# A change to a kernel

A Trainium2 kernel in raw Bass. Each change is traced through the code before it is run; then its result is given, and at the end why.

## The inputs

From the reference program:

~~~python
kernel_name = 'mk_vit_tower_d2_tok_img768_r4_ed369b'
~~~

The reference program's inputs, by name, type and shape:

~~~text
x: float32 [64, 224, 224, 3]
L0_tok_W: float32 [3840, 192]
L0_tok_b: float32 [192]
L0_attn_w_qkv: float32 [192, 576]
L0_attn_w_out: float32 [192, 192]
L0_ffn_qkv_w: float32 [192, 2304]
L0_ffn_qkv_b: float32 [2304]
L0_ffn_q_norm_w: float32 [64]
L0_ffn_q_norm_b: float32 [64]
L0_ffn_k_norm_w: float32 [64]
L0_ffn_k_norm_b: float32 [64]
L0_ffn_wg_w: float32 [192, 10]
L0_ffn_wg0_w: float32 [192, 2]
L0_ffn_wg1_w: float32 [192, 2]
L0_ffn_proj_w: float32 [768, 192]
L0_ffn_proj_b: float32 [192]
L1_attn_w_qkv: float32 [576, 192]
L1_attn_b_qkv: float32 [576]
L1_attn_w_proj: float32 [192, 192]
L1_attn_b_proj: float32 [192]
L1_ffn_w_fc_sh: float32 [192, 192]
L1_ffn_w_proj_sh: float32 [192, 192]
L1_ffn_w1: float32 [8, 192, 192]
L1_ffn_w2: float32 [8, 192, 192]
L1_ffn_router_w: float32 [8, 192]
L1_ffn_balance_bias: float32 [8]
~~~

## The kernel

This version passes the check below. Parts that the changes do not touch are left out, as marked.

~~~python
from contextlib import ExitStack
import concourse.bass as bass
from concourse import mybir
F32 = mybir.dt.float32
F32R = mybir.dt.float32r
U32 = mybir.dt.uint32
ALU = mybir.AluOpType
# ... lines 8 to 14 stand in the diff
IMS = 2
TT = IMS * TOK
NT = TT // HALF
NH = 12
EPS = 1e-5
GRID = 14
KC = 6
CLASSES = [("mid", "mid"), ("first", "mid"), ("last", "mid"), ("mid", "first"), ("mid", "last"),
           ("first", "first"), ("first", "last"), ("last", "first"), ("last", "last")]
# ... lines 24 to 29 left out
MOE_M = 14
# ... lines 31 to 56 left out
        self.sem, self.per = sem, per
    def wait(self, e, it, k=None):
        e.wait_ge(self.sem, it * self.per + (self.per if k is None else k))
class Banks:
    def __init__(self, banks, filled, stages):
        self.banks, self.filled = banks, filled
        self.first, self.readers = {}, []
# ... lines 64 to 67 left out
    def claim(self, pe, it, stage, k):
        n = self.first[stage] + k
        if n >= len(self.banks):
            signal, count = self.readers[n - len(self.banks)]
            signal.wait(pe, it, count)
        return self.banks[n % len(self.banks)]
    def fill(self, ins):
        ins.then_inc(self.filled, 1)
    def wait(self, e, it, stage, k):
        e.wait_ge(self.filled, it * self.total + self.first[stage] + k + 1)
        return self.banks[(self.first[stage] + k) % len(self.banks)]
def setup_and_patches(nc, a, w, h0):
    with ExitStack() as ctx:
        def sb(name, shape, dt=F32):
            return ctx.enter_context(nc.sbuf_tensor(name, shape, dt))
        def sem(name):
            return ctx.enter_context(nc.semaphore(name))
# ... lines 85 to 102 left out
        ps = [ctx.enter_context(nc.psum_tensor(f"ps_tok{i}", [128, 512], F32)) for i in range(2)]
# ... lines 104 to 145 left out
        def _(sp):
# ... lines 147 to 150 left out
            for dst, name in ((blockmean, "blockmean"), (qkb_in, "qkb"), (sel_in, "sel"), (w["ident"], "ident"),
# ... lines 152 to 154 left out
                sp.dma_start(dst[:, :], a[name]).then_inc(const_in, 16)
# ... lines 156 to 175 left out
        def _(pool):
# ... lines 177 to 186 left out
            def class_weights(c):
# ... lines 188 to 193 left out
                for k in range(1, 5):
                    for p0, p1, k0, k1 in crop_rows(c, k):
                        pool.wait_ge(summed, n)
                        nc.gpsimd.tensor_tensor(weff[p0:p1, k0:k1, :], weff[p0:p1, k0:k1, :],
                                                wtok[p0:p1, k, k0:k1, :], ALU.add).then_inc(summed, 1)
                        n += 1
                pool.wait_ge(weff_h, c + 1)
                nc.gpsimd.tensor_tensor(weffL[:, c % 2, :, :], weff[:, :, :],
                                        w32(weffH[:, c % 2, :, :]), ALU.subtract).then_inc(weff_l, 1)
# ... lines 203 to 206 left out
            for i, (kind, c0, c1) in enumerate(blocks):
                pool.wait_ge(split_h, i + 1)
                if kind == "cols":
                    n = c1 - c0
                    nc.gpsimd.tensor_tensor(w["Al"][:, c0:c1], stage[:, i % 2, 0, 0:n],
                                            w32(w["A"][:, c0:c1]), ALU.subtract).then_inc(split_l, 1)
                    pool.wait_ge(split_l, 2 * i + 1)
                    nc.gpsimd.tensor_tensor(w["B"][64:128, c0:c1], stage[64:128, i % 2, 1, 0:n],
                                            w32(w["B"][64:128, c0:c1]), ALU.subtract).then_inc(split_l, 1)
                else:
                    n = (c1 - c0) * D
                    nc.gpsimd.tensor_tensor(w["Kl"][:, c0 * D:c1 * D], stage[:, i % 2, 0, 0:n],
                                            w32(w["Kh"][:, c0 * D:c1 * D]), ALU.subtract).then_inc(split_l, 2)
# ... lines 220 to 224 left out
        def _(act):
            def weights_h(c):
# ... lines 227 to 229 left out
                nc.scalar.copy(weffH[:, c % 2, :, :], weff[:, :, :]).then_inc(weff_h, 1)
            def pixels_h(t, u):
# ... lines 232 to 235 left out
                nc.scalar.copy(pxH[:, u % 2, :], px[:, u, :]).then_inc(px_h, 1)
            weights_h(0)
            for i, (kind, c0, c1) in enumerate(blocks):
# ... lines 239 to 246 left out
                if kind == "cols":
                    nc.scalar.copy(w["A"][:, c0:c1], stage[:, i % 2, 0, 0:n])
                    nc.scalar.copy(w["B"][:, c0:c1], stage[:, i % 2, 1, 0:n]).then_inc(split_h, 1)
                else:
                    nc.scalar.copy(w["Kh"][:, c0 * D:c1 * D], stage[:, i % 2, 0, 0:n * D]).then_inc(split_h, 1)
# ... lines 252 to 254 left out
        def _(dve):
            n = 0
            for i in range(len(blocks)):
                if is_qk[i]:
# ... lines 259 to 261 left out
                    nc.vector.tensor_reduce(headsum[:, :, :], part, AX.X, ALU.add).then_inc(centred, 1)
                    dve.wait_ge(centred, n + 1)
                    nc.vector.tensor_scalar(headsum[:, :, :], headsum[:, :, :], 1.0 / 64, None,
                                            ALU.mult).then_inc(centred, 1)
                    dve.wait_ge(centred, n + 2)
                    nc.vector.tensor_tensor(part, part, headsum[:, :, :].unsqueeze(3).to_broadcast([128, 2, 12, 64]),
                                            ALU.subtract).then_inc(centred, 1)
# ... lines 269 to 273 left out
            nc.vector.tensor_tensor(w["f0qkb"][:, :], qkb_in[:, :], ps_mean[:, 0:12], ALU.subtract).then_inc(small, 1)
            def tile(t, u):
                dve.wait_ge(px_h, t + 1)
                nc.vector.tensor_tensor(pxL[:, u % 2, :], px[:, u, :], w32(pxH[:, u % 2, :]),
                                        ALU.subtract).then_inc(px_l, 1)
                dve.wait_ge(tok_ps, t + 1)
                since(dve, tok_out[u % 2], 8 * t - 8 * (u % 2))
                nc.vector.tensor_tensor(tok[:, u % 2, :], ps[u % 2][:, 0:D], tokb[:, :], ALU.add).then_inc(tok_sb, 1)
# ... lines 282 to 303 left out
def layers(nc, a, w, h0, out):
    with ExitStack() as ctx:
        def sb(name, shape, dt=F32):
            return ctx.enter_context(nc.sbuf_tensor(name, shape, dt))
        def sem(name):
            return ctx.enter_context(nc.semaphore(name))
# ... lines 310 to 327 left out
        P = 6
        work = sb("work", [128, P, TT])
        probs = work[0:HALF, :, :]
        qc = work
        mx = sb("mx", [HALF, NT, 66])
        m16 = qs[:, 8:10, :]
        rh = sb("rh", [128, 3, TT], F32R)
        rl = sb("rl", [128, 3, TT], F32R)
# ... lines 336 to 342 stand in the diff
        gmax = sb("gmax", [HALF, NT, 3])
        gsum = sb("gsum", [HALF, NT, 3])
        top8 = sb("top8", [HALF, NT, 8])
        idx8 = sb("idx8", [HALF, NT, 8], U32)
        idxf = sb("idxf", [HALF, NT, 8])
        hot = sb("hot", [HALF, NT, 10])
# ... lines 349 to 351 left out
        banks = [ctx.enter_context(nc.psum_tensor(f"ps{i}", [128, 512], F32)) for i in range(8)]
# ... lines 353 to 357 left out
        subs = ("a0", "f0", "a1", "f1")
# ... lines 359 to 363 left out
        xl = {s: signal(s + "_xl", 2) for s in subs}
        resid = {"a0": signal("a0_resid", 4), "f0": signal("f0_resid", 8), "a1": signal("a1_resid", 4),
# ... lines 366 to 386 left out
        row64 = signal("row64", 2)
        a1_bias = signal("a1_bias", 3)
        h_bias = signal("h_bias", 4)
        f_v = signal("f_v", 12)
        f_gate = signal("f_gate", 28)
        f_gexp = signal("f_gexp", 1)
        f_row = signal("f_row", 4)
        f_qc = signal("f_qc", 12)
        f_sq = signal("f_sq", 12)
        f_squ = signal("f_squ", 10)
        f_dev = signal("f_dev", 2)
        f_rs = signal("f_rs", 2)
        f_rsr = signal("f_rsr", 4)
        f_t = signal("f_t", 12)
        f_u = signal("f_u", 12)
        f_h = signal("f_h", 36)
        f_l = signal("f_l", 24)
        f_max = signal("f_max", 24)
        f_nm = signal("f_nm", 2)
        f_exp = signal("f_exp", 24)
        f_den = signal("f_den", 12)
        f_quot = signal("f_quot", 12)
        f_on = signal("f_on", 6)
# ... lines 410 to 415 left out
        m_c = signal("m_c", MOE_M)
        m_hid = signal("m_hid", MOE_M)
# ... lines 418 to 420 left out
        ident, eye, sel, sumcol = w["ident"], w["eye"], w["sel"], w["sumcol"]
        NREADY = 9
        def attention_fills(s):
            fills = [(s + "_x", 2, xl[s], after(0))]
            for m in range(2):
                if s == "a0":
                    fills += [(f"a0_q{m}", 1, q_l[s], after(2 * m + 1)), (f"a0_k{m}", 1, k_l[s], after(m))]
                else:
                    fills += [(f"a1_q{m}", 1, rope_b, after(2 * m)), (f"a1_k{m}", 1, rope_b, after(2 * m + 1))]
            fills += [(s + "_v", 2, va_in[s], after(0))]
            for stage, n in S1_S2:
                if stage == "S1":
                    fills += [(f"{s}_S1{n}", 4, maxes[s], after(4 * n))]
                elif stage == "mx":
                    fills += [(f"{s}_mx{n}", 1, nm[s], after(n))]
# ... lines 436 to 459 stand in the diff
        C = Banks(banks[4:], sem("c_filled"), c_fills)
        def tok(t):
            return slice(HALF * t, HALF * t + HALF)
        def img(im):
            return slice(TOK * im, TOK * im + TOK)
        def images(tile):
            return tile.rearrange("p (i t) -> p i t", i=IMS)
        def turn(table):
            return table[0:96, :].unsqueeze(1).to_broadcast([96, IMS, TOK])
        block = ctx.enter_context(nc.Block())
        @block.sync
        def _(sp):
# ... lines 472 to 477 left out
            def body(it, more):
                if more:
                    resid["a0"].wait(sp, it)
                    load(it + 1)
                resid["f1"].wait(sp, it)
# ... lines 483 to 488 left out
            sp.wait_ge(h_out, 16 * STEPS)
        @block.gpsimd
        def _(pool):
# ... lines 492 to 497 left out
            def rstd_of_tokens(it, s):
                stats[s].wait(pool, it)
                nc.gpsimd.tensor_tensor(vareps[:, :], bnmv[:, :, 1], eps[:, :].to_broadcast([HALF, NT]), ALU.add).then_inc(vare[s].sem, 1)
                vare[s].wait(pool, it)
                nc.gpsimd.tensor_tensor(rstd[:, :], vareps[:, :], mhalf[:, :].to_broadcast([HALF, NT]), ALU.pow).then_inc(rstds[s].sem, 1)
            def low(out_, full, high):
                return nc.gpsimd.tensor_tensor(out_, full, w32(high), ALU.subtract)
            def ones_beside_values(it, s):
                for t in range(NT):
                    ins = nc.gpsimd.memset(va[:, t, :, :, 16:32], 1.0)
                ins.then_inc(ones[s].sem, 1)
            def outputs(it, s):
                for g in range(3):
                    quot[s].wait(pool, it, g + 1)
                    if s == "a1":
                        nc.gpsimd.tensor_tensor(sc[:, g, :], sc[:, g, :], w["a1vb"][:, g:g + 1]
                                                .to_broadcast([128, TT]), ALU.add).then_inc(a1_bias.sem, 1)
                    on_h[s].wait(pool, it, g + 1)
                    low(rl[:, g, :], sc[:, g, :], rh[:, g, :]).then_inc(on_l[s].sem, 1)
            def body(it):
# ... lines 518 to 520 left out
                on_l["a0"].wait(pool, it)
                pool.sem_inc(held_pool, 1)
                nc.gpsimd.memset(w32(qs[64:65, 0:10, :]), 0.0).then_inc(row64.sem, 1)
                nc.gpsimd.memset(w32(ks[64:65, 0:4, :]), 1.0).then_inc(row64.sem, 1)
                row64.wait(pool, it)
                rstd_of_tokens(it, "f0")
# ... lines 527 to 545 stand in the diff
                        low(rl[:, i, :], sc[:, i, :], rh[:, i, :]).then_inc(f_onl.sem, 1)
                rstd_of_tokens(it, "a1")
                ones_beside_values(it, "a1")
                for i in range(4):
                    rope_s.wait(pool, it, i + 1)
                    nc.gpsimd.tensor_tensor(images(sa[0:96, i % 3, :]), images(sa[0:96, i % 3, :]), turn(w["cos"]),
                                            ALU.mult).then_inc(rope_c.sem, 1)
                    if i % 2:
                        k_h["a1"].wait(pool, it, i // 2 + 1)
                        low(k16[:, 1, i // 2, :], sc[0:96, i % 3, :], k16[:, 0, i // 2, :]).then_inc(k_l["a1"].sem, 1)
# ... lines 556 to 564 stand in the diff
                body(it)
        @block.scalar
        def _(act):
            def copy(out_, in_, scale=1.0):
                return nc.scalar.activation(out_, in_, ACT.Copy, scale=scale)
            def turned(it, s):
                for k, x in enumerate((xA, xB)):
                    bank = S.wait(act, it, s + "_x", k)
                    copy(x[:, 0, :], bank[:, 0:TT]).then_inc(xh[s].sem, 1)
            def attention(it, s, scale):
                def values_in():
                    for k in range(2):
                        bank = S.wait(act, it, s + "_v", k)
                        for x in range(2):
                            ins = copy(va[:, 2 * k + x, :, :, 0:16],
                                       bank[0:HALF, D * x:D * x + D].rearrange("p (a b d) -> p a b d", a=6, d=16))
                        ins.then_inc(va_in[s].sem, 1)
                def high(i, full):
                    if i % 2:
                        copy(k16[:, 0, i // 2, :], full).then_inc(k_h[s].sem, 1)
                    else:
                        for odd in range(2):
                            nc.scalar.activation(q16[:, 0, i // 2, odd, :], full, ACT.Identity,
                                                 scale=w["parity"][:, odd:odd + 1]).then_inc(q_h[s].sem, 1)
# ... lines 589 to 593 left out
                else:
                    def with_bias(i):
                        bank = S.wait(act, it, "a1_" + "qk"[i % 2] + str(i // 2), 0)
                        nc.scalar.activation(sa[0:96, i % 3, :], bank[0:96, 0:TT], ACT.Identity,
                                             bias=w["a1qkb"][:, 2 * (i % 2) + i // 2:2 * (i % 2) + i // 2 + 1]
# ... lines 599 to 608 left out
                def minus_max(t):
                    bank = S.wait(act, it, f"{s}_mx{t}", 0)
                    copy(m16[0:66, t, :], bank[0:66, 0:TT], scale=-1.0).then_inc(nm[s].sem, 1)
                def outputs_h(g):
# ... lines 613 to 616 left out
                    copy(rh[:, g, :], sc[:, g, :]).then_inc(on_h[s].sem, 1)
                for n in range(24):
# ... lines 619 to 621 left out
                    if n >= P:
                        b = (n - P) // 4
                        if b % 2:
                            C.wait(act, it, s + "_pv", b // 2)
                        else:
                            pvs[s].wait(act, it, b // 2 + 1)
                    ins = nc.scalar.activation(probs[:, n % P, :], bank[0:HALF, 0:TT], ACT.Exp, scale=scale)
                    ins.then_inc(exps[s].sem, 1)
                    if n in (15, 23):
                        outputs_h(n // 8 - 1)
                outputs_h(2)
            def body(it):
# ... lines 634 to 667 stand in the diff
                        bank = S.wait(act, it, f"f0_S2{s}", n)
                        if n >= P:
                            C.wait(act, it, f"f0_pv{s}", (n - P) // 2)
                        nc.scalar.activation(probs[:, n % P, :], bank[0:HALF, 0:TT], ACT.Exp, scale=0.125
# ... lines 672 to 677 stand in the diff
                turned(it, "a1")
                attention(it, "a1", 16.0 ** -0.5)
                turned(it, "f1")
                bank = S.wait(act, it, "f1_r", 0)
                nc.scalar.activation(lg[:, :, 0:8], bank[0:HALF, 0:NT * 8].rearrange("p (t e) -> p t e", e=8),
                                     ACT.Exp, scale=-1.0).then_inc(m_exp.sem, 1)
                bank = S.wait(act, it, "f1_c", 0)
                copy(rowH[0:28, :], bank[0:28, 0:TT]).then_inc(m_row.sem, 1)
                def relu(m):
                    bank_ = S.wait(act, it, f"f1_h{m}", 0)
                    if m >= 3:
                        m_hid.wait(act, it, m - 2)
                    nc.scalar.activation(sa[:, m % 3, :], bank_[:, 0:TT], ACT.Relu).then_inc(m_relu.sem, 1)
                relu(0)
                for m in range(MOE_M):
                    if m + 1 < MOE_M:
                        relu(m + 1)
                    m_hid.wait(act, it, m + 1)
                    if m >= 3:
                        m_used.wait(act, it, m - 2)
                    copy(rh[:, m % 3, :], sc[:, m % 3, :]).then_inc(m_h.sem, 1)
# ... lines 699 to 701 left out
        def _(dve):
            tt = nc.vector.tensor_tensor
# ... lines 704 to 707 left out
            def normalise(it, s, src):
# ... lines 709 to 715 left out
                for t in range(NT):
                    for d0, s0, n in ((0, 0, D), (D, 128, 256 - D)):
                        nc.vector.tensor_scalar(xn[:, t, d0:d0 + n], src[:, t, s0:s0 + n], bnmv[:, t, 0:1],
                                                rstd[:, t:t + 1], ALU.subtract, ALU.mult).then_inc(normed[s].sem, 1)
                for k, x in enumerate((xA, xB)):
                    bank = S.wait(dve, it, s + "_x", k)
                    xh[s].wait(dve, it, k + 1)
                    low(x[:, 1, :], bank[:, 0:TT], x[:, 0, :]).then_inc(xl[s].sem, 1)
# ... lines 724 to 726 left out
            def add_up(it, s, stage, src, n0=0):
                for t in range(NT):
                    bank = C.wait(dve, it, stage, t)
                    tt(h[:, t, :], src[:, t, :], bank[0:HALF, 0:D], ALU.add).then_inc(resid[s].sem, 1)
            def attention(it, s):
# ... lines 732 to 744 left out
                else:
                    swap = [(i // 16) * 16 + (i + 8) % 16 for i in range(32)]
                    def shuffled(i):
                        rope_b.wait(dve, it, i + 1)
                        hold(dve)
                        nc.vector.stream_shuffle(sc[0:96, i % 3, :], sa[0:96, i % 3, :], swap).then_inc(rope_s.sem, 1)
                    shuffled(0)
                    for i in range(4):
                        tile = sc[0:96, i % 3, :]
                        rope_s.wait(dve, it, i + 1)
                        tt(images(tile), images(tile), turn(w["sin"]), ALU.mult).then_inc(rope_p.sem, 1)
# ... lines 756 to 759 left out
                        tt(tile, sa[0:96, i % 3, :], tile, ALU.add).then_inc(rope_u.sem, 1)
# ... lines 761 to 768 left out
                to_all = [16 + i % 16 for i in range(32)]
                for g in range(3):
                    bank = C.wait(dve, it, s + "_pv", g)
                    hold(dve)
                    nc.vector.stream_shuffle(sa[:, g, :], bank[:, 0:TT], to_all).then_inc(dens[s].sem, 1)
                    dens[s].wait(dve, it, 2 * g + 1)
# ... lines 775 to 782 stand in the diff
                    if last:
                        f_gate.wait(dve, it, n[0])
# ... lines 785 to 796 stand in the diff
                step(nc.vector.reciprocal(gsum[:, :, :], gsum[:, :, :]))
                step(tt(lg[:, :, 0:10], lg[:, :, 0:10], gsum[:, :, 0:1].to_broadcast([HALF, NT, 10]),
                        ALU.mult), False)
                step(tt(pairs, pairs, gsum[:, :, 1:3].unsqueeze(3).to_broadcast([HALF, NT, 2, 2]), ALU.mult),
                     alone=True)
                top_two(step, lg, 10)
                step(tt(hot[:, :, :], hot[:, :, :], lg[:, :, 0:10], ALU.mult))
                step(nc.vector.tensor_reduce(gsum[:, :, 0], hot[:, :, :], AX.X, ALU.add))
                step(nc.vector.tensor_scalar(gsum[:, :, 0], gsum[:, :, 0], 2.0 ** -23, None, ALU.max))
                step(nc.vector.reciprocal(gsum[:, :, 0], gsum[:, :, 0]))
                step(tt(hot[:, :, :], hot[:, :, :], gsum[:, :, 0:1].to_broadcast([HALF, NT, 10]), ALU.mult))
                step(nc.vector.scalar_tensor_tensor(gm[:, :, 2:12], hot[:, :, :], 4.0,
                                                    lg[:, :, 11:12].to_broadcast([HALF, NT, 10]),
                                                    ALU.mult, ALU.mult), False)
                step(nc.vector.scalar_tensor_tensor(gm[:, :, 0:2], lg[:, :, 12:14], 4.0,
                                                    lg[:, :, 10:11].to_broadcast([HALF, NT, 2]),
                                                    ALU.mult, ALU.mult), False)
                assert n[0] == f_gate.per, n
# ... lines 815 to 825 left out
            def router(it):
                n = [0]
                def step(ins, last=True, alone=False):
                    n[0] += 1
                    ins.then_inc(m_gate.sem, 1)
                    if last:
                        m_gate.wait(dve, it, n[0])
                    if alone:
                        hold(dve)
# ... lines 835 to 837 left out
                step(nc.vector.reciprocal(score, score))
                step(tt(hot[:, :, 0:8], score, w["bal"][:, :].unsqueeze(1).to_broadcast([HALF, NT, 8]), ALU.add),
                     alone=True)
                top_two(step, hot, 8)
                step(tt(hot[:, :, 0:8], hot[:, :, 0:8], score, ALU.mult))
                step(nc.vector.tensor_reduce(gsum[:, :, 0], hot[:, :, 0:8], AX.X, ALU.add))
                step(nc.vector.tensor_scalar(gsum[:, :, 0], gsum[:, :, 0], 1e-20, None, ALU.add))
                step(nc.vector.reciprocal(gsum[:, :, 0], gsum[:, :, 0]))
                step(tt(hot[:, :, 0:8], hot[:, :, 0:8], gsum[:, :, 0:1].to_broadcast([HALF, NT, 8]), ALU.mult))
                step(nc.vector.tensor_copy(cm[:, :, 0:24].rearrange("p t (e r) -> p t e r", r=3),
                                           hot[:, :, 0:8].unsqueeze(3).to_broadcast([HALF, NT, 8, 3])), False)
                assert n[0] == m_gate.per, n
            def body(it):
                dve.wait_ge(h_in, 32 * it + 32)
                normalise(it, "a0", hin)
                attention(it, "a0")
                dve.wait_ge(h_out, 16 * it)
# ... lines 855 to 874 stand in the diff
                    for hd in range(6):
                        x, i = hd % 2, hd // 2
                        bank = C.wait(dve, it, f"f0_pv{s}", hd)
                        r, other = slice(64 * x, 64 * x + 64), slice(64 - 64 * x, 128 - 64 * x)
                        nc.vector.reciprocal(sa[r, i, :], bank[other, 0:TT]).then_inc(f_den.sem, 1)
                        f_den.wait(dve, it, 6 * s + hd + 1)
                        tt(sc[r, i, :], bank[r, 0:TT], sa[r, i, :], ALU.mult).then_inc(f_quot.sem, 1)
                    bank = S.wait(dve, it, f"f0_g{s}", 0)
                    f_row.wait(dve, it, 2 * s + 1)
                    low(rowH[64:76, :], bank[0:12, 0:TT], rowH[0:12, :]).then_inc(f_row.sem, 1)
                    f_quot.wait(dve, it, 6 * s + 6)
                    for i in range(3):
                        bank = S.wait(dve, it, f"f0_gb{s}", i)
                        nc.vector.scalar_tensor_tensor(sc[:, i, :], sc[:, i, :], w["f0vb"][:, 3 * s + i:3 * s + i + 1],
# ... lines 889 to 897 stand in the diff
                add_up(it, "a1", "a1_out", h)
                resid["a1"].wait(dve, it)
                normalise(it, "f1", h)
                router(it)
                bank = S.wait(dve, it, "f1_c", 0)
                m_row.wait(dve, it, 1)
                low(rowH[64:92, :], bank[0:28, 0:TT], rowH[0:28, :]).then_inc(m_row.sem, 1)
                for m in range(MOE_M):
                    bank = S.wait(dve, it, f"f1_cb{m}", 0)
                    m_relu.wait(dve, it, m + 1)
# ... lines 908 to 913 stand in the diff
                body(it)
        @block.tensor
        def _(pe):
            def mm(out_, lhs, rhs, first, last):
                return nc.tensor.matmul(out_, lhs, rhs, start=first, stop=last, skip_group_check=True)
            def features(out_, c0, n=128):
                c = slice(c0, c0 + n)
                mm(out_, w["A"][:, c], xA[:, 0, :], True, False)
                mm(out_, w["A"][:, c], xA[:, 1, :], False, False)
                mm(out_, w["Al"][:, c], xA[:, 0, :], False, False)
                mm(out_, w["B"][:, c], xB[:, 0, :], False, False)
                return mm(out_, w["B"][:, c], xB[:, 1, :], False, True)
            def rows(out_, t, c0, n):
                c = slice(c0, c0 + n)
                mm(out_, xA[:, 0, tok(t)], w["A"][:, c], True, False)
                mm(out_, xA[:, 0, tok(t)], w["Al"][:, c], False, False)
# ... lines 930 to 956 left out
            def attention(it, s, c_qk, c_v, group):
                turn_tokens(it, s)
                xl[s].wait(pe, it)
# ... lines 960 to 968 left out
                def largest_of(n):
# ... lines 970 to 972 left out
                    for i in range(4):
                        odd, im = i // 2, i % 2
# ... lines 975 to 983 left out
                def scores(b):
                    g, im = b // 2, b % 2
# ... lines 986 to 1000 left out
                def values(b):
                    g, im = b // 2, b % 2
# ... lines 1003 to 1012 left out
                    if im:
                        C.fill(last)
                    else:
                        last.then_inc(pvs[s].sem, 1)
                for stage, n in S1_S2:
                    if stage == "S1":
                        largest_of(n)
                    elif stage == "mx":
                        minus_max(n)
                    else:
                        scores(n)
                        if n:
                            values(n - 1)
                values(5)
                project(it, s + "_out", group, 3, on_l[s], lambda g: g + 1)
            def body(it):
# ... lines 1029 to 1058 stand in the diff
                                      ks[0:65, head, img(im)], True, True)
                        S.fill(last)
                    f_max.wait(pe, it, 12 * s + 12)
# ... lines 1062 to 1067 stand in the diff
                                o = bank[0:HALF, TOK * x:TOK * x + TOK]
                                keys = tok(2 * im + x)
                                mm(o, ks[0:65, hd, keys], qs[0:65, hd, img(im)], True, False)
                                mm(o, ks[0:65, hd, keys], qs[0:65, 6 + hd, img(im)], False, False)
                                mm(o, ks[0:65, 6 + hd, keys], qs[0:65, hd, img(im)], False, False)
                                last = mm(o, eye[0:76, hd:hd + 1].to_broadcast([76, HALF]), rowH[0:76, img(im)],
                                          False, True)
                            S.fill(last)
                    def values(hd):
                        head = 6 * s + hd
                        bank = C.claim(pe, it, f"f0_pv{s}", hd)
                        f_exp.wait(pe, it, 12 * s + 2 * hd + 2)
                        block_ = slice(0, 2) if head % 2 == 0 else slice(1, 3)
                        for im in range(IMS):
                            for x in range(2):
                                v = vf[:, 2 * im + x, head // 2, block_, :].rearrange("p a d -> p (a d)")
                                last = mm(bank[:, img(im)], v,
                                          probs[:, (2 * hd + im) % P, TOK * x:TOK * x + TOK], x == 0, x == 1)
                        C.fill(last)
                    scores(0)
                    for hd in range(1, 6):
                        scores(hd)
                        values(hd - 1)
# ... lines 1091 to 1100 stand in the diff
                xl["f1"].wait(pe, it)
                bank = S.claim(pe, it, "f1_r", 0)
                for t in range(NT):
                    last = rows(bank[0:HALF, 8 * t:8 * t + 8], t, C_RT, 8)
                S.fill(last)
                m_gate.wait(pe, it)
                turn_rows(it, "f1_c", cm, 28)
                m_row.wait(pe, it, 2)
                def hidden(m):
                    bank_ = S.claim(pe, it, f"f1_h{m}", 0)
                    S.fill(features(bank_[:, 0:TT], C_W1 + 128 * m))
                    bank_ = S.claim(pe, it, f"f1_cb{m}", 0)
                    S.fill(mm(bank_[:, 0:TT], sel[:, m, :], rowH[:, :], True, True))
# ... lines 1114 to 1135 left out
def vit_tower(nc, a, out):
    h0 = nc.dram_tensor("patch_tokens", (TOK * IMAGES, D), F32).ap()
    with ExitStack() as ctx:
        def sb(name, shape, dt=F32):
            return ctx.enter_context(nc.sbuf_tensor(name, shape, dt))
# ... lines 1141 to 1146 left out
            "f0qkb": sb("f0qkb", [128, 12]), "a1vb": sb("a1vb", [128, 3]), "f0pb": sb("f0pb", [HALF, D]),
# ... lines 1148 to 1151 left out
def constants():
# ... lines 1153 to 1159 left out
    sumcol = np.zeros((128, 22), np.float32)
# ... lines 1161 to 1172 left out
def lay_out(x, i):
# ... lines 1174 to 1187 left out
    def first(wt):
# ... lines 1189 to 1196 left out
    def spread(wo, bias=None):
# ... lines 1198 to 1235 left out
~~~

## The check

Each version is built for the chip and then run in the instruction-level simulator with its race detector on. The run must end, and the outputs must be finite and agree with the reference within bounds. A version can fail by a data race, a semaphore race, a deadlock, NaN or inf, wrong values, a read of memory that it has not written, or a refusal by the build. The simulator fills memory that was never written with NaN and refuses most reads of bytes that still belong to an earlier tile. The race detector takes semaphore waits and drains, with what follows from them, as order. Queue order serves between TensorE's matmuls and transposes, except in the row-tile case below; on another engine it does not order a compute instruction's write after an earlier compute instruction's read, whatever the distance. It also counts as data races, when nothing orders them, two engines on one PSUM bank and 32-partition quadrant, reads included; two matmuls from different row tiles of one tiling mode into one bank and quadrant; and two Pool instructions in which different Q7 cores both read or both write the same 16 partitions, the cores being counted from each operand's start partition. A wait on an engine's compute instruction covers its earlier compute instructions. Most reads of SBUF or PSUM bytes last written under another tensor's name are refused, padding included.

## Change 1, to the kernel above

~~~diff
--- before.py
+++ after.py
@@ -8,7 +8,7 @@
 ACT = mybir.ActivationFunctionType
 AX = mybir.AxisListType
 IMAGES = 64
-STEPS = 32
+STEPS = 2
 D = 192
 TOK = 196
 HALF = 98
@@ -336,7 +336,7 @@
         sa = sb("sa", [128, 3, TT])
         sc = sb("sc", [128, 3, TT])
         mx16 = [mx, sa[0:HALF, 1, 0:NT * 66].rearrange("p (t c) -> p t c", c=66)]
-        qvar = sc[0:12, 0, :]
+        qvar = sa[0:12, 0, :]
         xn = sa[0:HALF, :, :].rearrange("p a n -> p (a n)")[:, 0:NT * 256].rearrange("p (t c) -> p t c", c=256)
         rowH = sb("rowH", [SELROWS, TT], F32R)
         lg = sb("lg", [HALF, NT, 14])
@@ -436,24 +436,29 @@
                 else:
                     fills += [(f"{s}_S2{n}", 4, exps[s], after(4 * n))]
             return fills
+        BY_PAIR = [0, 3, 1, 4, 2, 5]
         S1_S2 = [("S1", 0), ("S1", 1), ("S1", 2), ("S1", 3), ("mx", 0), ("S1", 4), ("S2", 0), ("S1", 5),
                  ("S2", 1), ("mx", 1), ("S2", 2), ("S2", 3), ("S2", 4), ("S2", 5)]
         def after(n):
             return lambda k: n + k + 1
         s_fills = attention_fills("a0")
-        s_fills += [("f0_x", 2, xl["f0"], after(0)), ("f0_v", 8, f_v, lambda k: 3 * (k // 2) + 1 + 2 * (k % 2))]
+        s_fills += [("f0_x", 2, xl["f0"], after(0)), ("f0_qk0", 6, f_sq, after(0)),
+                    ("f0_v", 8, f_v, lambda k: 3 * (k // 2) + 1 + 2 * (k % 2))]
         for s in range(2):
-            s_fills += [(f"f0_qk{s}", 6, f_qc, after(6 * s)), (f"f0_var{s}", 1, f_dev, after(s)),
-                        (f"f0_rs{s}", 6, f_t, after(6 * s)), (f"f0_S1{s}", 12, f_max, after(12 * s)),
+            s_fills += [(f"f0_rs{s}", 6, f_t, after(6 * s)), (f"f0_S1{s}", 12, f_max, after(12 * s)),
                         (f"f0_mx{s}", 1, f_nm, after(s)), (f"f0_S2{s}", 12, f_exp, after(12 * s)),
-                        (f"f0_g{s}", 1, f_row, after(2 * s + 1)), (f"f0_gb{s}", 3, f_on, after(3 * s))]
+                        (f"f0_g{s}", 1, f_row, after(2 * s + 1))]
+            if s == 0:
+                s_fills += [("f0_qk1", 6, f_sq, after(6))]
+            s_fills += [(f"f0_gb{s}", 3, f_on, after(3 * s))]
         s_fills += attention_fills("a1")
         s_fills += [("f1_x", 2, xl["f1"], after(0)), ("f1_r", 1, m_exp, after(0)), ("f1_c", 1, m_row, after(1))]
         for m in range(MOE_M):
             s_fills += [(f"f1_h{m}", 1, m_relu, after(m)), (f"f1_cb{m}", 1, m_c, after(m))]
         c_fills = [("a0_pv", 3, quot["a0"], after(0)), ("a0_out", 4, resid["a0"], after(0))]
-        for s in range(2):
-            c_fills += [(f"f0_pv{s}", 6, f_quot, after(6 * s)), (f"f0_out{s}", 4, resid["f0"], after(4 * s))]
+        c_fills += [("f0_var0", 1, f_dev, after(0)), ("f0_pv0", 6, f_quot, after(0)), ("f0_var1", 1, f_dev, after(1)),
+                    ("f0_out0", 4, resid["f0"], after(0)), ("f0_pv1", 6, f_quot, after(6)),
+                    ("f0_out1", 4, resid["f0"], after(4))]
         c_fills += [("a1_pv", 3, quot["a1"], after(0)), ("a1_out", 4, resid["a1"], after(0)),
                     ("f1_y", 4, resid["f1"], after(0))]
         S = Banks(banks[:4], sem("s_filled"), s_fills)
@@ -527,19 +532,14 @@
                 normed["f0"].wait(pool, it)
                 for t in range(NT):
                     nc.gpsimd.tensor_tensor(h[:, t, :], h[:, t, :], w["f0pb"][:, :], ALU.add).then_inc(h_bias.sem, 1)
+                h_bias.wait(pool, it)
                 for s in range(2):
-                    for i in range(6):
-                        f_qc.wait(pool, it, 6 * s + i + 1)
-                        if i >= 3:
-                            f_squ.wait(pool, it, 6 * s + i - 2)
-                        nc.gpsimd.tensor_tensor(sa[:, i % 3, :], qc[:, i, :], qc[:, i, :],
-                                                ALU.mult).then_inc(f_sq.sem, 1)
-                    for i in range(6):
+                    for k, i in enumerate(BY_PAIR):
                         dst = qs if i < 3 else ks
                         for x in range(2):
                             hd = 2 * (i % 3) + x
-                            f_h.wait(pool, it, 18 * s + 3 * i + 1 + 2 * x)
-                            high = dst[0:64, hd, :] if x == 0 else rh[64:128, i % 3, :]
+                            f_h.wait(pool, it, 18 * s + 3 * k + 1 + 2 * x)
+                            high = dst[0:64, hd, :] if x == 0 else rh[64:128, k % 3, :]
                             low(dst[0:64, 6 + hd, :], qc[64 * x:64 * x + 64, i, :], high).then_inc(f_l.sem, 1)
                     for i in range(3):
                         f_onh.wait(pool, it, 3 * s + i + 1)
@@ -556,9 +556,6 @@
                 outputs(it, "a1")
                 rstd_of_tokens(it, "f1")
                 for m in range(MOE_M):
-                    m_c.wait(pool, it, m + 1)
-                    nc.gpsimd.tensor_tensor(sc[:, m % 3, :], sc[:, m % 3, :], sa[:, m % 3, :], ALU.mult
-                                            ).then_inc(m_hid.sem, 1)
                     m_h.wait(pool, it, m + 1)
                     low(rl[:, m % 3, :], sc[:, m % 3, :], rh[:, m % 3, :]).then_inc(m_l.sem, 1)
             with pool.Fori(0, STEPS) as it:
@@ -634,34 +631,45 @@
                 turned(it, "a0")
                 attention(it, "a0", float(D) ** -0.5)
                 turned(it, "f0")
-                for t in range(NT):
+                def values_in(t):
                     for k in range(2):
                         bank = S.wait(act, it, "f0_v", 2 * t + k)
                         copy(vf[:, t, 3 * k:3 * k + 3, 0:3:2, :],
                              bank[0:HALF, 0:384].rearrange("p (a x d) -> p a x d", a=3, d=64)).then_inc(f_v.sem, 1)
                         if k == 1:
                             copy(lg[:, t, :], bank[0:HALF, 384:398]).then_inc(f_v.sem, 1)
-                f_gate.wait(act, it, 4)
-                nc.scalar.activation(lg[:, :, :], lg[:, :, :], ACT.Exp).then_inc(f_gexp.sem, 1)
-                for s in range(2):
+                def q_and_k(s):
                     for i in range(6):
                         bank = S.wait(act, it, f"f0_qk{s}", i)
                         tile = 3 * s + i % 3 + (6 if i >= 3 else 0)
-                        ins = nc.scalar.activation(qc[:, i, :], bank[:, 0:TT], ACT.Identity,
-                                                   bias=w["f0qkb"][:, tile:tile + 1])
-                        ins.then_inc(f_qc.sem, 1)
-                    bank = S.wait(act, it, f"f0_var{s}", 0)
+                        bias = w["f0qkb"][:, tile:tile + 1]
+                        nc.scalar.activation(qc[:, i, :], bank[:, 0:TT], ACT.Identity, bias=bias).then_inc(f_qc.sem, 1)
+                        if i >= 3:
+                            f_squ.wait(act, it, 5 * s + i - 2)
+                        elif s:
+                            f_quot.wait(act, it, 2 * i + 2)
+                        nc.scalar.activation(sa[:, i % 3, :], bank[:, 0:TT], ACT.Square, bias=bias).then_inc(f_sq.sem, 1)
+                q_and_k(0)
+                values_in(0)
+                for s in range(2):
+                    bank = C.wait(act, it, f"f0_var{s}", 0)
                     nc.scalar.activation(qvar, bank[0:12, 0:TT], ACT.Sqrt, bias=eps[0:12, :]).then_inc(f_dev.sem, 1)
+                    if s == 0:
+                        for t in range(1, NT):
+                            values_in(t)
                     f_rs.wait(act, it, s + 1)
                     copy(rowH[0:12, :], qvar).then_inc(f_rsr.sem, 1)
-                    for i in range(6):
-                        f_u.wait(act, it, 6 * s + i + 1)
+                    if s == 0:
+                        f_gate.wait(act, it, 4)
+                        nc.scalar.activation(lg[:, :, :], lg[:, :, :], ACT.Exp).then_inc(f_gexp.sem, 1)
+                    for k, i in enumerate(BY_PAIR):
+                        f_u.wait(act, it, 6 * s + k + 1)
                         dst = qs if i < 3 else ks
                         for x in range(2):
                             copy(dst[0:64, 2 * (i % 3) + x, :], qc[64 * x:64 * x + 64, i, :]).then_inc(f_h.sem, 1)
-                        if i >= 3:
-                            f_l.wait(act, it, 12 * s + 2 * i - 4)
-                        copy(rh[64:128, i % 3, :], qc[64:128, i, :]).then_inc(f_h.sem, 1)
+                        if k >= 3:
+                            f_l.wait(act, it, 12 * s + 2 * k - 4)
+                        copy(rh[64:128, k % 3, :], qc[64:128, i, :]).then_inc(f_h.sem, 1)
                     bank = S.wait(act, it, f"f0_mx{s}", 0)
                     copy(rowH[0:6, :], bank[0:6, 0:TT], scale=-1.0).then_inc(f_nm.sem, 1)
                     for n in range(12):
@@ -672,6 +680,8 @@
                                              ).then_inc(f_exp.sem, 1)
                     bank = S.wait(act, it, f"f0_g{s}", 0)
                     copy(rowH[0:12, :], bank[0:12, 0:TT]).then_inc(f_row.sem, 1)
+                    if s == 0:
+                        q_and_k(1)
                     for i in range(3):
                         f_on.wait(act, it, 3 * s + i + 1)
                         copy(rh[:, i, :], sc[:, i, :]).then_inc(f_onh.sem, 1)
@@ -775,8 +785,7 @@
                     nc.vector.reciprocal(sa[:, g, :], sa[:, g, :]).then_inc(dens[s].sem, 1)
                     dens[s].wait(dve, it, 2 * g + 2)
                     tt(sc[:, g, :], bank[:, 0:TT], sa[:, g, :], ALU.mult).then_inc(quot[s].sem, 1)
-            def gates(it):
-                n = [0]
+            def gates(it, n, first):
                 def step(ins, last=True, alone=False):
                     n[0] += 1
                     ins.then_inc(f_gate.sem, 1)
@@ -785,12 +794,15 @@
                     if alone:
                         hold(dve)
                 pairs = lg[:, :, 10:14].rearrange("p t (a b) -> p t a b", b=2)
-                f_v.wait(dve, it)
-                step(nc.vector.tensor_reduce(gmax[:, :, 0], lg[:, :, 0:10], AX.X, ALU.max), False)
-                step(nc.vector.tensor_reduce(gmax[:, :, 1:3], pairs, AX.X, ALU.max))
-                step(tt(lg[:, :, 0:10], lg[:, :, 0:10], gmax[:, :, 0:1].to_broadcast([HALF, NT, 10]),
-                        ALU.subtract), False)
-                step(tt(pairs, pairs, gmax[:, :, 1:3].unsqueeze(3).to_broadcast([HALF, NT, 2, 2]), ALU.subtract))
+                if first:
+                    f_v.wait(dve, it)
+                    step(nc.vector.tensor_reduce(gmax[:, :, 0], lg[:, :, 0:10], AX.X, ALU.max), False)
+                    step(nc.vector.tensor_reduce(gmax[:, :, 1:3], pairs, AX.X, ALU.max))
+                    step(tt(lg[:, :, 0:10], lg[:, :, 0:10], gmax[:, :, 0:1].to_broadcast([HALF, NT, 10]),
+                            ALU.subtract), False)
+                    step(tt(pairs, pairs, gmax[:, :, 1:3].unsqueeze(3).to_broadcast([HALF, NT, 2, 2]),
+                            ALU.subtract))
+                    return
                 f_gexp.wait(dve, it)
                 step(nc.vector.tensor_reduce(gsum[:, :, 0], lg[:, :, 0:10], AX.X, ALU.add), False)
                 step(nc.vector.tensor_reduce(gsum[:, :, 1:3], pairs, AX.X, ALU.add))
@@ -855,20 +867,26 @@
                 add_up(it, "a0", "a0_out", hin)
                 resid["a0"].wait(dve, it)
                 normalise(it, "f0", h)
-                gates(it)
+                steps = [0]
                 for s in range(2):
                     f_dev.wait(dve, it, s + 1)
                     nc.vector.reciprocal(qvar, qvar).then_inc(f_rs.sem, 1)
                     f_rsr.wait(dve, it, 2 * s + 1)
                     low(rowH[64:76, :], qvar, rowH[0:12, :]).then_inc(f_rsr.sem, 1)
-                    for i in range(6):
-                        bank = S.wait(dve, it, f"f0_rs{s}", i)
-                        f_qc.wait(dve, it, 6 * s + i + 1)
+                    if s == 0:
+                        gates(it, steps, True)
+                    else:
+                        add_up(it, "f0", "f0_out0", h)
+                    f_qc.wait(dve, it, 6 * s + 6)
+                    for k, i in enumerate(BY_PAIR):
+                        bank = S.wait(dve, it, f"f0_rs{s}", k)
                         tt(qc[:, i, :], qc[:, i, :], bank[:, 0:TT], ALU.mult).then_inc(f_t.sem, 1)
-                        f_t.wait(dve, it, 6 * s + i + 1)
-                        k = 2 * (i // 3)
-                        nc.vector.tensor_scalar(qc[:, i, :], qc[:, i, :], w["f0n"][:, k:k + 1],
-                                                w["f0n"][:, k + 1:k + 2], ALU.mult, ALU.add).then_inc(f_u.sem, 1)
+                        f_t.wait(dve, it, 6 * s + k + 1)
+                        c = 2 * (i // 3)
+                        nc.vector.tensor_scalar(qc[:, i, :], qc[:, i, :], w["f0n"][:, c:c + 1],
+                                                w["f0n"][:, c + 1:c + 2], ALU.mult, ALU.add).then_inc(f_u.sem, 1)
+                    if s == 0:
+                        gates(it, steps, False)
                     for n in range(12):
                         bank = S.wait(dve, it, f"f0_S1{s}", n)
                         largest(bank, 2 * (n % 2), 6 * s + n // 2).then_inc(f_max.sem, 1)
@@ -889,9 +907,8 @@
                                                        bank[:, 0:TT], ALU.add, ALU.mult).then_inc(f_on.sem, 1)
                     if s == 0:
                         h_bias.wait(dve, it)
-                    else:
-                        resid["f0"].wait(dve, it, 4)
-                    add_up(it, "f0", f"f0_out{s}", h)
+                resid["f0"].wait(dve, it, 4)
+                add_up(it, "f0", "f0_out1", h)
                 resid["f0"].wait(dve, it)
                 normalise(it, "a1", h)
                 attention(it, "a1")
@@ -908,6 +925,8 @@
                     if m >= 3:
                         m_l.wait(dve, it, m - 2)
                     tt(sc[:, m % 3, :], sa[:, m % 3, :], bank[:, 0:TT], ALU.mult).then_inc(m_c.sem, 1)
+                    m_c.wait(dve, it, m + 1)
+                    tt(sc[:, m % 3, :], sc[:, m % 3, :], sa[:, m % 3, :], ALU.mult).then_inc(m_hid.sem, 1)
                 add_up(it, "f1", "f1_y", h)
             dve.wait_ge(ready, NREADY)
             with dve.Fori(0, STEPS) as it:
@@ -1029,30 +1048,42 @@
                 attention(it, "a0", C_A0QK, C_A0QK + D, K_O0)
                 turn_tokens(it, "f0")
                 xl["f0"].wait(pe, it)
-                for t in range(NT):
+                def values_of(t):
                     for k, (c, n) in enumerate(((C_F0V, NV0), (C_F0V + NV0, NV1))):
                         bank = S.claim(pe, it, "f0_v", 2 * t + k)
                         S.fill(rows(bank[0:HALF, 0:n], t, c, n))
-                for s in range(2):
+                def variance(s, i):
+                    if i == 0:
+                        C.claim(pe, it, f"f0_var{s}", 0)
+                    bank = C.banks[C.first[f"f0_var{s}"] % 4]
+                    f_sq.wait(pe, it, 6 * s + i + 1)
+                    last = mm(bank[0:12, 0:TT], sumcol[:, 10 - 2 * i:22 - 2 * i], sa[:, i % 3, :], i == 0, i == 5)
+                    if i < 5:
+                        last.then_inc(f_squ.sem, 1)
+                    else:
+                        C.fill(last)
+                def q_and_k(s):
                     for i in range(6):
                         tile = 3 * s + i % 3 + (6 if i >= 3 else 0)
                         bank = S.claim(pe, it, f"f0_qk{s}", i)
                         S.fill(features(bank[:, 0:TT], C_F0QK + 128 * tile))
-                    bank = S.claim(pe, it, f"f0_var{s}", 0)
-                    for i in range(6):
-                        f_sq.wait(pe, it, 6 * s + i + 1)
-                        last = mm(bank[0:12, 0:TT], sumcol[:, 10 - 2 * i:22 - 2 * i], sa[:, i % 3, :], i == 0, i == 5)
-                        if i < 5:
-                            last.then_inc(f_squ.sem, 1)
-                    S.fill(last)
+                        if i >= 2:
+                            variance(s, i - 2)
+                q_and_k(0)
+                values_of(0)
+                variance(0, 4)
+                variance(0, 5)
+                for t in range(1, NT):
+                    values_of(t)
+                row64.wait(pe, it)
+                for s in range(2):
                     f_rsr.wait(pe, it, 2 * s + 2)
-                    for i in range(6):
-                        bank = S.claim(pe, it, f"f0_rs{s}", i)
+                    for k, i in enumerate(BY_PAIR):
+                        bank = S.claim(pe, it, f"f0_rs{s}", k)
                         S.fill(mm(bank[:, 0:TT], sel[:, i, :], rowH[:, :], True, True))
-                    f_l.wait(pe, it, 12 * s + 12)
-                    row64.wait(pe, it)
                     for n in range(12):
                         head, im = n // 2, n % 2
+                        f_h.wait(pe, it, 18 * s + 6 * (head // 2) + 6)
                         bank = S.claim(pe, it, f"f0_S1{s}", n)
                         for x in range(2):
                             last = mm(bank[0:HALF, TOK * x:TOK * x + TOK], qs[0:65, head, tok(2 * im + x)],
@@ -1062,6 +1093,7 @@
                     turn_rows(it, f"f0_mx{s}", mx[:, :, 6 * s:6 * s + 6], 6)
                     f_nm.wait(pe, it, s + 1)
                     def scores(hd):
+                        f_l.wait(pe, it, 12 * s + 4 * (hd // 2) + 4)
                         for im in range(IMS):
                             bank = S.claim(pe, it, f"f0_S2{s}", 2 * hd + im)
                             for x in range(2):
@@ -1091,10 +1123,15 @@
                     values(5)
                     f_gate.wait(pe, it)
                     turn_rows(it, f"f0_g{s}", gm, NH)
+                    if s == 0:
+                        q_and_k(1)
                     f_row.wait(pe, it, 2 * s + 2)
                     for i in range(3):
                         bank = S.claim(pe, it, f"f0_gb{s}", i)
                         S.fill(mm(bank[:, 0:TT], sel[:, 3 * s + i, :], rowH[:, :], True, True))
+                    if s == 0:
+                        variance(1, 4)
+                        variance(1, 5)
                     project(it, f"f0_out{s}", K_PJ + 3 * s, 3, f_onl, lambda g: 3 * s + g + 1)
                 attention(it, "a1", C_A1QK, C_A1V, K_O1)
                 turn_tokens(it, "f1")
~~~

### Trace

1. Hunks, in order.
- `STEPS` 32 to 2: trip counts and h_out total.
- `qvar` moves from `sc[0:12, 0, :]` to `sa[0:12, 0, :]`.
- Bank lists: `f0_qk0` now precedes `f0_v`, `f0_qk1` follows `f0_g0`, both released by `f_sq`. `f0_var*` moves from S to C, and `BY_PAIR` is new.
- Pool: squares removed, lows taken in `BY_PAIR` order, `h_bias.wait` added, MoE `m_hid` product removed.
- ACT: `q_and_k(s)` writes qc and squares into sa; `q_and_k(1)` runs inside s=0; `lg` Exp is later; copies follow `BY_PAIR`.
- DVE: `gates` split, `f0_out0` added in s=1, `m_hid` product taken over.
- PE: variance interleaved; `f_l.wait(pe, it, 12 * s + 12)` before S1 is gone, replaced by `f_h` per pair before S1 and `f_l` per pair before S2.

2. STEPS. `IMAGES = 64` and `IMS = 2` would take 32 steps. The lines that index images are left out, so whether 2 steps give a full output is not shown. The same count serves every Fori printed, and `h_out, 16 * STEPS` follows it.

3. S order on PE. The list has f0_x, qk0 (6), v (8), rs0. PE runs `q_and_k(0)`, `values_of(0)`, `values_of(1..3)`, then rs0, which is the same order. Does qk0[4] stall? It needs `f_sq` 1: ACT's first square, which waits for nothing when s=0. ACT at i=3 waits for `f_squ` 1, given by variance(0,0) after PE's i=2 fill. At i=5 it waits for 3, given by variance(0,2) after the i=4 fill. No cycle there.

4. C order: a0_out, var0, pv0 (6), var1, out0 (4), pv1, out1. `variance` claims at i == 0 and later uses `C.banks[C.first[...] % 4]`, equal to the claim's bank for that n. var1 reuses the bank four places back, pv0[2], released at `f_quot` 3, which DVE gives. out0[3] needs var1's release, `f_dev` 2; variance(1,5) is issued before `project`, and ACT's Sqrt for s=1 comes after its `f_onh` copies. DVE reads out0 in s=1 after `f_rsr`. This closes.

5. gb0 claims need `f_sq` of qk1[2..4], that is 9 to 11. ACT's i=4 waits for `f_squ` 5+2=7, given inside `q_and_k(1)`. After gb0, variance(1,4) and (1,5) run. `f_squ` reaches 10 an iteration, its declared period, so both match.

6. sa. In s=1 the squares overwrite `sa[:, i]`, which DVE used for heads 2i and 2i+1: waits `f_quot` 2, 4, 6 cover exactly those heads, and DVE's earlier read of qvar in `low` too. Tiles 3 to 5 wait for variance 0 to 2 through `f_squ`. qvar's Sqrt waits for the C fill on the sixth variance matmul, so PE's reads of tile 0 are done. In normalise, xn is read by PE before the qk0 fills that ACT waits on.

7. rowH. In s=1 ACT's copy of qvar to `rowH[0:12, :]` follows var1's fill, issued after the gb0 matmuls that read rowH; the skill's PSUM page says matmuls complete in program order, so those reads are over. The `lg` chain: DVE `gates(..., True)` waits for all 12 `f_v`, and ACT gives them before waiting on `f_rs`, which DVE has already signalled. The second half waits for `f_gexp`. No cycle.

8. MoE on DVE: `m_c.wait(dve, it, m + 1)` orders the second product after the first, and `m_l.wait(dve, it, m - 2)` guards the sc slot against Pool's low. ACT's Relu waits for `m_hid` m-2 before reusing sa. For m=3: slot 0, m_hid 1, m_l 1. m=13: slot 1, both 11. Fine. Its operands are two SBUF tiles starting at partition 0, legal.

9. Which waits went with the removed `f_l.wait(pe, it, 12 * s + 12)`? It kept more than the lows in qs and ks: `qc = work` and `probs = work[0:HALF, :, :]` share bytes. Pool's `low(dst[0:64, 6 + hd, :], qc[64 * x:64 * x + 64, i, :], high)` reads qc[i]; ACT's Exp writes `probs[:, n % P, :]`. With 12 lows done before any S1, every read preceded every Exp.

10. Low counts for s=0, order 0,3,1,4,2,5: tile 0 gives f_l 1–2, tile 3 gives 3–4, tile 1 gives 5–6, tile 4 gives 7–8, tile 2 gives 9–10, tile 5 gives 11–12. ACT's own waits are `f_l.wait(act, it, 12 * s + 2 * k - 4)` for k=3,4,5: 2, 4, 6. So ACT has 6 when it begins the Exps.

11. Exps by hand, PE wait being `12 * s + 4 * (hd // 2) + 4`.
- n=0, tile 0, needs 2: has 6.
- n=1, tile 1, needs 6: has 6.
- n=2 (hd=1), tile 2, needs 10. `scores(1)` waited for 4, ACT has 6. Not covered.
- n=3, tile 3, needs 4: covered.
- n=4 (hd=2), tile 4, needs 8: `scores(2)` waited for 8, covered.
- n=5, tile 5, needs 12: `scores(2)` gave 8. Not covered.

12. Is there another path from Pool's ninth or tenth low to Exp n=2? `if n >= P: C.wait(...)` skips n=2. S1 waits only for `f_h`, incremented by ACT. `f_max` and `f_nm` come from DVE's `largest` on S1 banks and ACT's copy. The S bank releases for S2 are `f_exp`, `f_nm` and `f_max`; none is Pool's. PE's program order is scores(0), scores(1), values(0), scores(2), so no later f_l wait precedes scores(1). The body of `largest` and of `hold` is left out; no printed line there names f_l.

13. Overlap: Pool reads qc[:, 2] in partitions 0–63, then 64–127; Exp n=2 writes partitions 0–97 of the same tile. A write after a read across two engines with no semaphore between. The skill's overview says the engines run in parallel and synchronize only through semaphores. The 12 S1 pairs and the max usually give Pool time, so values may be right, but that is no order for the detector.

14. Other places: tiles written by `q_and_k(1)` follow scores(4)'s f_l 12, so they are safe from Pool. `rh` slots reused for `f_onh` come after that too.

15. Weighing: no deadlock or illegal operand appears. The faults are Exp n=2 on `work` tile 2 and n=5 on tile 5 against Pool's lows, in the first iteration at s=0. They hold on every schedule as missing order. The forecast is a data race between ACT's Exp and Pool's subtract.

Verdict before the run: it fails with a data race (chance of passing: 7 in 100).

### Result

The version failed with a data race.

~~~text
RaceCondition: Single-core race (core 0)
WRITE(work) without proper synchronization with prior op READ(work) which is Pool instruction #192, but this WRITE is only synchronized with Pool instructions through #189.
Prior Instruction I-1938 :  PL TensorTensor wait:S[f_h]>=R[Pool_tmp_1935] out=[dt.float32r@qs_set+3920:[[4704, 64], [1, 392]]] in=[dt.float32@work_set+784:[[2352, 64], [1, 392]], dt.float32@qs_set+1568:[[4704, 64], [1, 392]]] op=AluOpType.subtract  update:S[f_l]++1
Current Instruction I-2481 : ACT Activation wait:S[s_filled]>=R[Activation_tmp_2478] out=[dt.float32@work_set+784:[[2352, 98], [1, 392]]] in=[dt.float32@ps3_set:[[512, 98], [1, 392]], 0, 0.125, 0] func=ActivationFunctionType.Exp  update:S[f_exp]++1
~~~

## Trying a fix

Steps 11 and 13 found it: ACT's I-2481 is Exp n=2 on `work` tile 2; Pool #192 still reads it, and only #189 is covered. Each first Exp needs its tile's `f_l` count. `STEPS = 2` covers 4 of 64 images and likely leaves output unwritten.

~~~diff
--- before.py
+++ after.py
@@ -9,5 +9,5 @@
 AX = mybir.AxisListType
 IMAGES = 64
-STEPS = 2
+STEPS = 32
 D = 192
 TOK = 196
@@ -677,4 +677,6 @@
                         if n >= P:
                             C.wait(act, it, f"f0_pv{s}", (n - P) // 2)
+                        else:
+                            f_l.wait(act, it, 12 * s + 2 * BY_PAIR.index(n) + 2)
                         nc.scalar.activation(probs[:, n % P, :], bank[0:HALF, 0:TT], ACT.Exp, scale=0.125
                                              ).then_inc(f_exp.sem, 1)
~~~

Tiles 0 to 5 now wait for `f_l` 2, 6, 10, 4, 8 and 12, plus 12 when s=1, so both Pool reads of a tile precede its Exp. Pool's lows need only `f_h` counts that ACT gave earlier, so no cycle arises, and 24 matches the declared period. With 32 steps all 64 images are covered. The remaining risk is a second race in the reordered code, or in a left-out line, that the first one hid. Chance of passing: 83 in 100.

The patched version passed the check.

The run confirms that this ACT wait leaves no race that the check reports; the patched version was not run on a chip. The patch cures the fault: each count is the last low of its tile. It gives up overlap: n=3 stands behind n=2's wait for 10. "Pool's lows need only `f_h` counts" is false: `h_bias.wait(pool, it)` precedes them, and the s=0 `f_onh` waits precede the s=1 lows, both harmlessly. `STEPS` rests on left-out lines, untested alone.

## Why change 1 failed

The rule comes from the code's semaphores and the message: a write must be ordered after the earlier read of the same bytes, here by a semaphore wait. The old `f_l.wait(pe, it, 12 * s + 12)` before S1 protected the passing kernel. A chip could be harmed (not run): the Trainium skill's architecture page says engines synchronize only through semaphores and calls unsynced access a real hazard, so Exp could overwrite qc before Pool reads it.

The trace in hindsight. Steps 9 to 12 decided it. Steps 9 to 11 hold, and so does the conclusion of step 12; its words "S1 waits only for `f_h`" leave out the bank claims, which wait for DVE's `f_t` and `f_max`, not for Pool. The n=5 pair is not shown by the run; it follows from the same count, and the patched version covers it with a wait for 12. Step 15 names s=0 alone, but the counts carry `12 * s`, so s=1 lacked the same order. Step 2's doubt on `STEPS` is not settled by the message, and the passing run, which has 32, does not show whether 2 would pass. Step 12 leaned on left-out `largest` and `hold`; the message shows that no order came from them. Step 13's remark that Pool usually has time is a guess.

To carry over. When a wait for all of a helper engine's reads is split into per-group waits, recount, for each tile of a buffer that is written again, under the same or another name, which read count the overwriting instruction has really waited for, itself or through another engine's wait, in the new processing order.
